# A change to a kernel

A Trainium2 kernel in raw Bass. Each change is traced through the code before it is run; then its result is given, and at the end why.

## The inputs

From the reference program:

~~~python
kernel_name = 'mk_xattn_ffn_d2_seqx_r4_8605e3'
~~~

The reference program's inputs, by name, type and shape:

~~~text
x: float32 [4, 512, 512]
ctx_1024: float32 [4, 64, 256]
mask_BxS2_bf1: bool [4, 64]
L0_xattn_Wq: float32 [512, 2048]
L0_xattn_Wk: float32 [256, 1024]
L0_xattn_Wv: float32 [256, 1024]
L0_xattn_Wo: float32 [2048, 512]
L0_ffn_gate_weight: float32 [8, 512]
L0_ffn_gate_up_weights: float32 [8, 704, 512]
L0_ffn_down_weights: float32 [8, 512, 352]
L0_ffn_shared_gate_up: float32 [1408, 512]
L0_ffn_shared_down: float32 [512, 704]
L1_xattn_Wq: float32 [512, 2048]
L1_xattn_Wk: float32 [256, 2048]
L1_xattn_Wv: float32 [256, 2048]
L1_xattn_Wo: float32 [2048, 512]
L1_xattn_gq: float32 [128]
L1_xattn_gk: float32 [128]
L1_ffn_gate_w: float32 [8, 512]
L1_ffn_w1: float32 [8, 352, 512]
L1_ffn_w2: float32 [8, 352, 512]
L1_ffn_w3: float32 [8, 512, 352]
L1_ffn_sw1: float32 [704, 512]
L1_ffn_sw2: float32 [704, 512]
L1_ffn_sw3: float32 [512, 704]
~~~

## The kernel

This version passes the check below. Parts that the changes do not touch are left out, as marked.

~~~python
from contextlib import ExitStack
import concourse.bass as bass
from concourse import mybir
ALU = mybir.AluOpType
ACT = mybir.ActivationFunctionType
F32 = mybir.dt.float32
F32R = mybir.dt.float32r
I32 = mybir.dt.int32
U8 = mybir.dt.uint8
AX = mybir.AxisListType.X
P = 128
B, T, D = 4, 512, 512
KC = D // P
NT = B * T // P
TB = T // P
H, DH, S, CD = 16, 128, 64, 256
HS = H * S
BS = B * S
CC = CD // P
HG = 4
# ... lines 21 to 23 left out
E, F = 8, 352
NJ = 2
FC = -(-F // P)
LAP = FC * P - F
MAX_BLOCKS = (2 * NT * P + E * (P - 1)) // P
# ... lines 29 to 31 left out
MASKED = -(2.0 ** 100)
assert ZERO_BLOCKS * (NT - TB + 1) == MAX_BLOCKS
assert NT == 2 * E
def after(eng, sem, value):
    if not isinstance(value, int) or value > 0:
        eng.wait_ge(sem, value)
class Chain:
    def __init__(self, eng, sem):
        self.eng, self.sem, self.n = eng, sem, 0
    def __call__(self, ins):
        self.n += 1
        ins.then_inc(self.sem, 1)
        self.eng.wait_ge(self.sem, self.n)
def names(ctx, nc, tag):
    def sb(name, shape, dt=F32):
        return ctx.enter_context(nc.sbuf_tensor(f"{tag}_{name}", shape, dt))
    def ps(name, shape, dt=F32):
        return ctx.enter_context(nc.psum_tensor(f"{tag}_{name}", shape, dt))
    sems = []
    def sem(name):
        sems.append(nc.alloc_semaphore(f"{tag}_{name}"))
        return sems[-1]
# ... lines 54 to 57 left out
    ctx.callback(release)
    return sb, ps, sem
def matmul3(pe, out, hi_w, lo_w, hi_x, lo_x, start, stop):
# ... lines 61 to 87 stand in the diff
            ksq = sb("ksq", [P, GK, BS])
            krs = sb("krs", [P, GK, BS])
# ... lines 90 to 98 stand in the diff
        s_vproj = sem("vproj")
        s_sq = sem("sq")
# ... lines 101 to 116 left out
        wk_v = wk.rearrange("(c p) n -> p c n", p=P)
        wv_v = wv.rearrange("(c p) n -> p c n", p=P)
        wq_v = wq_t.rearrange("(h d) n -> d h n", d=DH)
        wo_v = wo.rearrange("(h d) n -> d h n", d=DH)
        block = ctx.enter_context(nc.Block())
        def groups(eng, step):
            for g in range(NG):
# ... lines 124 to 137 stand in the diff
            for par in range(2):
                sp.sem_inc(s_vstored[par], STORES)
            if NG > 2:
                sp.wait_ge(s_vproj, 1)
                load_kv(2, 0)
            early(sp)
            def step(g, par, i, last):
# ... lines 145 to 147 left out
                for half in range(2):
                    heads = slice(half * HG // 2, (half + 1) * HG // 2)
                    sp.wait_ge(s_vcopy, HG * g + heads.stop + 1)
# ... lines 151 to 153 left out
                    for b in STORED:
                        sp.dma_start(v_d[b, bass.ds(g * HG + heads.start, HG // 2)].rearrange("h s n -> s h n"),
                                     v_st[(b % 2) * S:(b % 2 + 1) * S, par, b // 2, heads]).then_inc(
                                         s_vstored[par], 16)
                if last >= 2:
                    sp.wait_ge(s_aunit, HG * (g + 1))
                    sp.wait_ge(s_vunit, HG * (g + 1))
# ... lines 161 to 165 left out
        def _(pe):
            pe.wait_ge(s_ctx, 16)
            def project(g, par, i):
                pe.wait_ge(s_wkv[par], 32 * (i + 1))
# ... lines 170 to 182 stand in the diff
                if normed:
                    if g == 0:
                        pe.wait_ge(s_g, 1)
                    pe.wait_ge(s_sq, 2 * (g + 1))
                    for h in range(GK):
                        mm = pe.matmul(k_ps[:, h, 0:BS], ones[:], ksq[:, h, :], start=True, stop=True)
                    mm.then_inc(s_ss, 1)
            def units(g, par, some):
                for u in some:
                    pe.wait_ge(s_vcopy, HG * g + u + 1)
                    h = u // rep
                    for p in range(2):
                        mm = pe.matmul(unit_ps[:, 0, p * 512:(p + 1) * 512], vT[:, par, h, p * P:(p + 1) * P],
                                       wo_sb[:, par, u, :], start=True, stop=True)
                    mm.then_inc(s_vunit, 1)
                    if u % rep == 0:
                        pe.wait_ge(s_k, GK * (g + 1) + h + 1)
                    pe.wait_ge(s_acopy, HG * g + u + 1)
                    for c in range(KC):
                        mm = pe.matmul(unit_ps[:, 1, c * BS:(c + 1) * BS], wq_sb[:, par, u, c * P:(c + 1) * P],
                                       kT[:, par, h, :], start=True, stop=True)
                    mm.then_inc(s_aunit, 1)
# ... lines 205 to 217 left out
        def _(act):
# ... lines 219 to 240 left out
            def stores(g, par, half):
                heads = half * HG // 2
                act.wait_ge(s_acopy, HG * g + heads + HG // 2 + 1)
                for b in STORED:
                    act.dma_start(a_d[b].rearrange("p (c n) -> p c n", c=KC)[
                        :, :, bass.ds((g * HG + heads) * S, HG // 2 * S)],
                                  a_st[:, par, :, b, heads * S:(heads + HG // 2) * S]).then_inc(s_astored[par], 16)
# ... lines 248 to 266 left out
        def _(dve):
            dve.sem_inc(s_vcopy, 1)
            dve.sem_inc(s_k, GK)
            dve.sem_inc(s_v, 1)
# ... lines 271 to 277 stand in the diff
                dve.memset(maskcol[:], 1.0).then_inc(s_maskcol, 1)
            if normed:
                dve.sem_inc(s_rs, 1)
                dve.tensor_tensor(g_sb[:], gq_sb[:], gk_sb[:], ALU.mult).then_inc(s_g, 1)
            def projected(g, par):
                dve.wait_ge(s_kproj, g + 1)
                if normed:
                    dve.tensor_scalar(kT[:, par], k_ps[:, :, 0:BS], g_sb[:, 0:1], None, ALU.mult).then_inc(s_sq, 1)
                else:
                    dve.tensor_copy(kT[:, par], k_ps[:, :, 0:BS]).then_inc(s_k, GK)
                dve.wait_ge(s_vproj, g + 1)
                dve.tensor_copy(vT[:, par], v_ps[:, :, 0:BS]).then_inc(s_v, 1)
            def normalise(g, par, heads):
                if normed:
                    dve.wait_ge(s_root, g + 1)
                    for h in heads:
                        dve.reciprocal(krs[:, h], krs[:, h]).then_inc(s_rec, 1)
                        dve.wait_ge(s_rec, GK * g + h + 1)
                        dve.tensor_tensor(kT[:, par, h], kT[:, par, h], krs[:, h], ALU.mult).then_inc(s_k, 1)
# ... lines 297 to 299 left out
            def v_copies(g, par, some):
                for u in some:
                    dve.wait_ge(s_vunit, HG * g + u + 1)
# ... lines 303 to 305 left out
                    dve.tensor_tensor(v_st[:, par, :, u, :], unit_ps[:, 0, :].rearrange("p (a n) -> p a n", a=2),
                                      maskcol[:].unsqueeze(2).to_broadcast([P, 2, D]), ALU.mult).then_inc(s_vcopy, 1)
# ... lines 308 to 325 left out
        def _(pool):
            if mask is not None:
# ... lines 328 to 336 stand in the diff
    dve.memset(carrier, 0.0)
    dve.bn_aggr(mv, stats).then_inc(sem, 1)
    dve.wait_ge(sem, count + 2)
    dve.tensor_scalar(mv[:, 1:2], mv[:, 1:2], EPS, None, ALU.add).then_inc(sem, 1)
def tiles(eng, step, unrolled=False):
# ... lines 342 to 346 left out
    with eng.Fori(0, B - 1) as b:
        for j in range(1, TB + 1):
            step(TB * b + j, j % TB, b + j // TB, TB)
    for t in range(TB * (B - 1) + 1, NT):
        step(t, t % TB, B - 1, NT - t)
# ... lines 352 to 358 stand in the diff
        NB = 1 if normed else 2
        a_hi = [sb(f"a_hi{i}", [P, KC, HS], F32R) for i in range(NB)]
# ... lines 361 to 369 left out
        power = sb("power", [P, 1])
        x_hi = sb("x_hi", [P, 2, KC, P], F32R)
# ... lines 372 to 378 stand in the diff
        p_lo = sb("p_lo", [P, NQ, P], F32R)
        y, xn2 = y2[:, 0], y2[:, 1]
        mv2 = sb("mv2", [P, 2])
        rstd2 = sb("rstd2", [P, 1])
        if normed:
            wq_hi = sb("wq_hi", [P, KC, H * DH], F32R)
            wq_lo = sb("wq_lo", [P, KC, H * DH], F32R)
            qsq = sb("qsq", [P, 512])
            ssq = sb("ssq", [P, H])
            rq = sb("rq", [P, H])
        if zero_rows is not None:
# ... lines 390 to 399 stand in the diff
        pt_ps = ps("pt_ps", [P, NQ, P])
        o_ps = ps("o_ps", [P, D])
        NQG = H * DH // 512
        a_raw3 = a_raw[:].rearrange("p (c n) -> p c n", c=KC)
        v_raw3 = v_raw[:].rearrange("p (q n) -> p q n", q=NQ)
        made = lambda i: i + 1 if normed else (0, 2, 1, 3).index(i) + 1
# ... lines 406 to 449 left out
        s_mask = sem("mask")
        s_bias = sem("bias")
# ... lines 452 to 455 left out
        def _(sp):
# ... lines 457 to 466 left out
            if mask is not None:
                sp.dma_start(mask_u8[:], mask.rearrange("(o b) s -> o (b s)", o=1)).then_inc(s_mask, 16)
# ... lines 469 to 473 left out
            if kept:
# ... lines 475 to 480 stand in the diff
                        s_x[(j + 3) % TB], 16)
# ... lines 482 to 504 left out
                sp.dma_start(x_out[bass.ds(t * P, P), :], y).then_inc(s_store, 16)
# ... lines 506 to 513 left out
        def _(pe):
            def transposes(t):
                pe.wait_ge(s_xn, t + 1)
                pe.wait_ge(s_xlo, t + 1)
                for c in range(KC):
                    mm = pe.transpose(xt_ps[:, c, :], xn[:, c * P:(c + 1) * P], ident[:])
                mm.then_inc(s_xt, 1)
            def queries(t, j):
                pe.wait_ge(s_xlo, t + 2)
                for n in range(NQG):
# ... lines 524 to 526 left out
                    for c in range(KC):
                        mm = matmul3(pe, q_ps[:, n % 2, :], x_hi[:, j % 2, c, :], x_lo[:, j % 2, c, :],
# ... lines 529 to 531 left out
            def scores(t, j, b, half):
# ... lines 533 to 538 left out
                cols = slice(half * 512, (half + 1) * 512)
                for c in range(KC):
                    mm = matmul3(pe, out, x_hi[:, j % 2, c, :], x_lo[:, j % 2, c, :], a_hi[buf(b)][:, c, cols],
                                 a_lo[buf(b)][:, c, cols], c == 0, c == KC - 1 and mask is None)
                if mask is not None:
                    mm = pe.matmul(out, ones[:], bias[:, b:b + 1, :].to_broadcast([P, H // 2, S]),
                                   start=False, stop=True)
                mm.then_inc(s_scores, 1)
            def prob_transposes(t):
                pe.wait_ge(s_prob, t + 1)
                pe.wait_ge(s_plo, t + 1)
                for q in range(NQ):
                    mm = pe.transpose(pt_ps[:, q, :], p_sb[:, 2 * q:2 * q + 2, :].rearrange("p a s -> p (a s)"),
                                      ident[:])
                mm.then_inc(s_pt, 1)
            def outputs(t, j, b):
                pe.wait_ge(s_plo, t + 2)
                pe.wait_ge(s_y, t + 1)
                for q in range(NQ):
                    if j == 0 and q % (NQ // 2) == 0:
                        pe.wait_ge(s_vlo[q // (NQ // 2)], 2 * (b + 1))
                    mm = matmul3(pe, o_ps[:], p_hi[:, q, :], p_lo[:, q, :], v_hi[buf(b)][:, q, :],
# ... lines 561 to 586 left out
        def _(act):
# ... lines 588 to 663 left out
        def _(dve):
# ... lines 665 to 723 left out
            def step(t, j, b, left):
# ... lines 725 to 744 left out
                if not normed and b + 1 < B:
# ... lines 746 to 749 left out
            norm_end(0, 0)
# ... lines 751 to 765 stand in the diff
                                  ALU.subtract).then_inc(s_wqlo[0], 1)
# ... lines 767 to 788 left out
        def _(pool):
# ... lines 790 to 854 left out
            if zero_rows is not None:
# ... lines 856 to 860 left out
RANK_STEP = NT + 1
# ... lines 862 to 868 stand in the diff
def first_step(v):
# ... lines 870 to 880 left out
STAGE_AT = {RANK_STEP + 2: (3, 4), RANK_STEP + 3: (5, 6, 7), RANK_STEP + 4: (8, 9), RANK_STEP + 5: (10, 11, 12),
# ... lines 882 to 888 stand in the diff
        slot = sb("slot", [P, 2, NT], I32)
# ... lines 890 to 893 left out
        row_weight = sb("row_weight", [P, MAX_BLOCKS])
# ... lines 895 to 901 stand in the diff
        d_lo = sb("d_lo", [P, FC, D], F32R)
# ... lines 903 to 906 left out
        act_gate = sb("act_gate", [P, F])
        hidden = sb("hidden", [P, F])
        hT = sb("hT", [P, FC, P], F32R)
        hT_lo = sb("hT_lo", [P, FC, P], F32R)
        staged = sb("staged", [P, STAGED, D + NOTES])
        rank_code = sb("rank_code", [P, E])
        block_start = sb("block_start", [P, MAX_BLOCKS])
        count_i = sb("count_i", [P, E], I32)
        earlier_r = sb("earlier_r", [P, P], F32R)
# ... lines 916 to 922 stand in the diff
        scratch = w_gu[:, SECOND_SLOT].rearrange("p c n -> p (c n)")
        taken = [0]
        def temporary(*shape):
            size = 1
            for k in shape:
# ... lines 928 to 966 left out
        s_reset = sem("reset")
# ... lines 968 to 976 stand in the diff
        s_const = sem("const")
# ... lines 978 to 982 left out
        s_guhi = sem("guhi")
        s_gulo = [sem(f"gulo{i}") for i in range(2)]
# ... lines 985 to 989 left out
        s_gate = sem("gate")
# ... lines 991 to 1004 left out
        block = ctx.enter_context(nc.Block())
        full = (FC - 1) * P
        def row_tile(a, m):
            return a[m * P:(m + 1) * P, :]
        def raw_gu(e, c):
            if isinstance(e, int):
                return w_gu[:, e, c].rearrange("p (k n) -> p k n", k=2)
            return w_gu[:, bass.ds(e, 1), c].rearrange("p e (k n) -> p (e k) n", k=2)
        def raw_d(e, j):
            if isinstance(e, int):
                return w_d[:, e, j]
            return w_d[:, bass.ds(e, 1), j].rearrange("p e n -> p (e n)")
# ... lines 1017 to 1020 left out
        def all_scattered(eng):
            for m in range(NT - STAGED, NT):
                eng.wait_ge(*scattered(m))
        class Expert:
            def __init__(self, eng):
                self.eng, self.known = eng, {}
            def __call__(self, v):
                if v < 2:
                    return (FIRST_SLOT, SECOND_SLOT)[v]
                k = v - 2
# ... lines 1031 to 1037 stand in the diff
                eng.wait_ge(s_lap, 1)
                eng.wait_ge(s_rawd, 32)
            elif v == 1 and what == 0:
                eng.wait_ge(s_lap, 2)
                eng.wait_ge(s_second, 48)
# ... lines 1043 to 1049 stand in the diff
                sp.dma_start(src[:, n % 2], row_tile(xn_d, tile_at(n))).then_inc(s_src[n % 2], 16)
            def load_residual(n):
# ... lines 1052 to 1054 left out
                sp.dma_start(res[:, n % 2], row_tile(x_in if n < STEP_F else x_mid, m)).then_inc(s_res[n % 2], 16)
            def load_down(e, s, w):
                sp.dma_start(w_d[:, e, 0:FC - 1], dn[w, 0:full].rearrange("(j p) n -> p j n", p=P)).then_inc(s, 16)
                sp.dma_start(w_d[LAP:P, e, FC - 1], dn[w, full:F]).then_inc(s, 16)
            def load_expert(e):
                sp.dma_start(w_gu[:, e], gu[e]).then_inc(s_experts, 16)
                load_down(e, s_experts, e)
            def load_staged(m):
# ... lines 1063 to 1065 left out
                sp.dma_start(staged[:, i, 0:D], row_tile(xn_d, m)).then_inc(s_staged[i], 16)
# ... lines 1067 to 1069 left out
            def weights(n):
                if n == 0:
                    sp.dma_start(w_gu[:, SECOND_SLOT], gu[E + 1]).then_inc(s_second, 16)
# ... lines 1073 to 1080 left out
            def last_expert(n):
# ... lines 1082 to 1086 left out
                if late == 2:
                    sp.wait_ge(s_dlo, 2 * FC)
                    load_down(SECOND_SLOT, s_experts, SECOND_SLOT)
            def step(n):
# ... lines 1091 to 1095 left out
                if n < STEP_E:
                    sp.wait_ge(s_y, n + 1)
                    sp.dma_start(row_tile(x_mid if n < STEP_F else x_out, tile_at(n)), y[:, n % 2]).then_inc(
# ... lines 1099 to 1106 left out
                if n == RESET_STEP:
                    sp.dma_start(row_tile(x_out, NT), row_tile(x_in, 0)).then_inc(s_spare, 16)
                k = n - NOTE_STEP
                if 0 <= k < 3:
                    all_scattered(sp)
                    sp.dma_start(sorted_notes[:, k * NOTE_BLOCKS:(k + 1) * NOTE_BLOCKS], block_notes(k)).then_inc(
# ... lines 1113 to 1123 stand in the diff
            for n in range(STEP_E):
# ... lines 1125 to 1130 stand in the diff
                pe.wait_ge(s_src[m % 2], 16 * (m // 2 + 1))
                after(pe, s_xT, m)
                after(pe, s_xTl, m)
                for c in range(KC):
                    mm = pe.transpose(xt_ps[:, c, :], src[:, m % 2, c * P:(c + 1) * P], ident[:])
# ... lines 1136 to 1154 stand in the diff
                pe.wait_ge(s_either, 1)
                pe.matmul(rank_ps, earlier_r[:], either_r[:], start=True, stop=False)
                pe.matmul(rank_ps, ones_r[:], before_r[:, 0:NT, :], start=False, stop=True).then_inc(s_ht, 1)
                pe.matmul(count_ps, ones_r[:], before_r[:, NT, :], start=True, stop=True).then_inc(s_rank, 1)
            def hidden_transposes(n):
# ... lines 1160 to 1162 left out
                for j in range(FC):
                    f0 = min(j * P, F - P)
                    mm = pe.transpose(ht_ps[:, j, :], hidden[:, f0:f0 + P], ident[:])
                if n == RANK_STEP:
                    ranks_product()
                else:
                    mm.then_inc(s_ht, 1)
            def down(n):
# ... lines 1171 to 1175 left out
                for j in range(FC):
                    if v is not None:
                        pe.wait_ge(s_dlo, FC * v + j + 1)
                    mm = matmul3(pe, y_ps[:, n % 2, :], hT[:, j, :], hT_lo[:, j, :], d_hi[:, j, :], d_lo[:, j, :],
                                 j == 0, j == FC - 1)
                    mm.then_inc(s_d_used, 1)
# ... lines 1182 to 1188 stand in the diff
                if n + 1 < STEPS:
                    gate_up(n + 1, range(1))
# ... lines 1191 to 1193 left out
                if n + 1 < STEPS:
                    gate_up(n + 1, range(1, KC))
                down(n)
        @block.scalar
        def _(act):
# ... lines 1199 to 1203 left out
            def load_rows(n):
                act.wait_ge(s_xt, n - 1)
                if routed(n):
                    all_scattered(act)
                    rows = row_tile(sorted_d, n - STEP_E)[:, 0:D]
                else:
                    rows = row_tile(xn_d, tile_at(n))
                act.dma_start(src[:, n % 2], rows).then_inc(s_src[n % 2], 16)
            def gate_high():
                act.wait_ge(s_gatew, 16)
                act.activation(gu_hi[:, :, :, F:F + GL], gate_sb[:].rearrange("p c (k e) -> p c k e", k=2),
                               ACT.Copy).then_inc(s_gatehi, 1)
            def gu_high(v, c):
                weights_loaded(act, v, c)
                if v > 0:
                    act.wait_ge(s_gu_used, KC * (first_step(v) - 1) + c + 1)
                act.activation(gu_hi[:, c, :, 0:F], raw_gu(expert(v), c), ACT.Copy).then_inc(s_guhi, 1)
            def d_high(v):
                weights_loaded(act, v, "d")
                for j in range(FC):
                    if v > 0:
                        act.wait_ge(s_d_used, FC * (first_step(v) - 1) + j + 1)
# ... lines 1226 to 1230 left out
            def silu(n):
                act.wait_ge(s_gu_used, KC * (n + 1))
                after(act, s_h, n)
                act.activation(act_gate[:], gu_ps[:, n % 2, 0, 0:F], ACT.Silu).then_inc(s_gate, 1)
            def hidden_copy(n):
                act.wait_ge(s_ht, n + 1)
                after(act, s_d_used, FC * n)
                act.activation(hT[:], ht_ps[:, 0:FC], ACT.Copy).then_inc(s_hT, 1)
# ... lines 1239 to 1242 left out
            def rows_result(n):
                act.wait_ge(s_d_used, FC * (n + 1))
                k = n - STEP_E
                if k == 0:
                    act.wait_ge(s_weights, 1)
                if k < 2:
# ... lines 1249 to 1261 stand in the diff
            for n in range(STEPS):
                v_gu, v_d = fresh(n + 2), fresh(n + 1)
                if v_gu is not None:
                    gu_high(v_gu, 0)
                hidden_copy(n)
                if v_gu is not None:
# ... lines 1268 to 1287 left out
        def _(dve):
            expert = Expert(dve)
            chain = Chain(dve, s_step)
            def rows_low(m):
                dve.wait_ge(s_xT, m + 1)
                dve.tensor_tensor(xT_lo[:, m % 2], xt_ps[:], xT[:, m % 2].bitcast(F32), ALU.subtract).then_inc(
                    s_xTl, 1)
            def gate_low():
                dve.wait_ge(s_gatehi, 1)
                dve.tensor_tensor(gu_lo[:, :, :, F:F + GL], gate_sb[:].rearrange("p c (k e) -> p c k e", k=2),
# ... lines 1298 to 1304 stand in the diff
                e = expert(v)
                for j in range(FC):
                    dve.wait_ge(s_dhi, FC * v + j + 1)
                    dve.tensor_tensor(d_lo[:, j], raw_d(e, j), d_hi[:, j].bitcast(F32), ALU.subtract).then_inc(
                        s_dlo, 1)
            def product(n):
                dve.wait_ge(s_gate, n + 1)
                after(dve, s_ht, n)
                dve.tensor_tensor(hidden[:], act_gate[:], gu_ps[:, n % 2, 1, 0:F], ALU.mult).then_inc(s_h, 1)
            def hidden_low(n):
                dve.wait_ge(s_hT, n + 1)
                dve.tensor_tensor(hT_lo[:], ht_ps[:, 0:FC], hT[:].bitcast(F32), ALU.subtract).then_inc(s_hTl, 1)
# ... lines 1317 to 1325 left out
            def route_first():
                dve.wait_ge(s_logits, NT)
                dve.wait_ge(s_const, 6)
                dve.wait_ge(s_gulo[0], 4)
# ... lines 1330 to 1385 left out
            def row_weights():
# ... lines 1387 to 1390 left out
                chain(dve.tensor_tensor(block_code[:], block_code[:], sorted_notes[:, :, 2], ALU.mult))
                chain(dve.tensor_tensor(row_weight[:], row_weight[:], block_code[:], ALU.add))
                chain(dve.tensor_copy(row_token[:], sorted_notes[:, :, 3]))
                dve.sem_inc(s_weights, 1)
            def result(n):
                dve.wait_ge(s_res[n % 2], 16 * (n // 2 + 1))
# ... lines 1397 to 1407 stand in the diff
                v_gu, v_d = fresh(n + 2), fresh(n + 1)
                hidden_low(n)
                if v_gu is not None:
                    gu_low(v_gu, 1)
                if n + 2 < STEPS:
                    rows_low(n + 2)
# ... lines 1414 to 1439 left out
        def _(pool):
# ... lines 1441 to 1452 stand in the diff
                      allow_small_or_imprecise_dtypes=True).then_inc(s_const, 1)
            pool.memset(ones, 1.0).then_inc(s_const, 1)
            pool.wait_ge(s_const, 3)
            pool.affine_select(out=earlier, in_=ones, compare_op=ALU.is_gt, fill=0.0, base=0,
                               pattern=[[1, P]], channel_multiplier=-1).then_inc(s_const, 1)
# ... lines 1458 to 1464 stand in the diff
            pool.iota(blank[:, :, NOTES - 1], [[0, NOTE_BLOCKS]], base=NT * P, channel_multiplier=1,
# ... lines 1466 to 1468 left out
            gu_low(1)
# ... lines 1470 to 1481 left out
            def add_rows(k):
                pool.wait_ge(s_ye, k + 1)
                after(pool, s_add, 16 * k)
                pool.indirect_dma_start(out=x_out, out_offset=bass.IndirectOffsetOnAxis(
                    ap=row_token[:, k:k + 1], axis=0), in_=y[:, k % 2], in_offset=None, compute_op=ALU.add).then_inc(
                        s_add, 16)
            for k in range(MAX_BLOCKS):
# ... lines 1489 to 1494 left out
                    add_rows(k - 3)
# ... lines 1496 to 1502 stand in the diff
        return nc.dram_tensor(name, shape, F32, kind="Internal").ap()
    x = ins["x"].rearrange("b t d -> (b t) d")
    sorted_d = dram("sorted_rows", (MAX_BLOCKS * P, D + NOTES))
    a_d = dram("a", (B, P, KC * HS))
    v_d = dram("v", (B, H, S, D))
    x1, x2, x4, x5 = (dram(f"x{i}", (B * T, D)) for i in (1, 2, 4, 5))
    x3 = dram("x3", (B * T + P, D))
    xn_d = dram("xn", (B * T, D))
    with ExitStack() as whole:
        sb, ps, sem = names(whole, nc, "all")
        ident = sb("ident", [P, P])
# ... lines 1514 to 1525 stand in the diff
                    s_wqraw = [sem(f"wqraw{i}") for i in range(PARTS)] if wq is not None else None
                    tiles_x = attention.enter_context(nc.sbuf_tensor(f"x{layer}_tiles", [P, TB, D], F32))
                    def early(sp):
                        if layer == 1:
                            sp.wait_ge(s_add[0], 16 * MAX_BLOCKS)
                        for t in range(TB):
                            sp.dma_start(tiles_x[:, t], x_in[t * P:(t + 1) * P, :]).then_inc(s_x[t], 16)
                        if wq is not None:
                            for n in range(PARTS):
                                sp.dma_start(wq_staged(a_raw, v_raw, n), wq.rearrange("(c p) n -> p c n", p=P)[
# ... lines 1536 to 1550 stand in the diff
    from concourse.bass_utils import run_bass_kernel_spmd as run
    a = {k: np.asarray(v) for k, v in inputs.items()}
    def chunks(w):
        return np.swapaxes(w.reshape(w.shape[:-2] + (KC, P, w.shape[-1])), -3, -2)
    def gate_up(experts, shared_gate, shared_up):
        halves = np.concatenate([shared_gate.reshape(NJ, F, D), shared_up.reshape(NJ, F, D)], axis=1)
        return chunks(np.swapaxes(np.concatenate([experts, halves], axis=0), 1, 2))
# ... lines 1558 to 1560 left out
    data = {
        "x": a["x"], "ctx_t": a["ctx_1024"].reshape(BS, CD).T, "mask": a["mask_BxS2_bf1"],
        "ident": np.eye(P, dtype=np.float32),
        "wk0": a["L0_xattn_Wk"], "wv0": a["L0_xattn_Wv"], "wq_t0": a["L0_xattn_Wq"].T, "wo0": a["L0_xattn_Wo"],
        "wk1": a["L1_xattn_Wk"], "wv1": a["L1_xattn_Wv"], "wq_t1": a["L1_xattn_Wq"].T, "wo1": a["L1_xattn_Wo"],
        "wq1": a["L1_xattn_Wq"], "gq": a["L1_xattn_gq"], "gk": a["L1_xattn_gk"],
# ... lines 1567 to 1574 left out
    arrays, ins = {}, {}
    for name, value in data.items():
        value = np.ascontiguousarray(value)
        arrays[f"in_{name}"] = value
        ins[name] = nc.dram_tensor(f"in_{name}", value.shape, mybir.dt.from_np(value.dtype), kind="ExternalInput").ap()
# ... lines 1580 to 1582 left out
~~~

## The check

Each version is built for the chip and then run in the instruction-level simulator with its race detector on. The run must end, and the outputs must be finite and agree with the reference within bounds. A version can fail by a data race, a semaphore race, a deadlock, NaN or inf, wrong values, a read of memory that it has not written, or a refusal by the build. The simulator fills memory that was never written with NaN and refuses most reads of bytes that still belong to an earlier tile.

## Change 1, to the kernel above

~~~diff
--- before.py
+++ after.py
@@ -61,27 +61,37 @@
     pe.matmul(out, hi_w, hi_x, start=start, stop=False)
     pe.matmul(out, hi_w, lo_x, start=False, stop=False)
     return pe.matmul(out, lo_w, hi_x, start=False, stop=stop)
-def prep(nc, tag, kv_heads, ctx_t, wk, wv, wq_t, wo, gq, gk, mask, a_d, v_d, early, kept=None):
-    normed = gq is not None
+PREP_SIZE = 4 * CC * (BS + 2 * HG * DH)
+PREP_AT = 229344 - 4 * E * KC * 2 * F
+def load_group(sp, first, ctx_t, wk, wv, s_group):
+    cols = first[1].shape[2]
+    sp.dma_start(first[0][:], ctx_t.rearrange("(c p) n -> p c n", p=P)).then_inc(s_group[0], 16)
+    for to, of in zip(first[1:], (wk, wv)):
+        sp.dma_start(to[:], of.rearrange("(c p) n -> p c n", p=P)[:, :, 0:cols]).then_inc(s_group[1], 16)
+def prep(nc, tag, kv_heads, ctx_t, wk, wv, wq_t, wo, gq, gk, mask, a_d, v_d, early, gk_pair, first, s_group,
+         loaded, kept=None):
+    normed = mask is None
     rep = H // kv_heads
     GK = HG // rep
     cols = GK * DH
     with ExitStack() as ctx:
         sb, ps, sem = names(ctx, nc, tag)
-        ctx_sb = sb("ctx", [P, CC, BS])
-        wk_sb = sb("wk", [P, 2, CC, cols])
-        wv_sb = sb("wv", [P, 2, CC, cols])
+        ctx_sb = first[0]
+        wk_sb = [first[1], sb("wk", [P, CC, cols])]
+        wv_sb = [first[2], sb("wv", [P, CC, cols])]
         wq_sb = sb("wq", [P, 2, HG, D])
         wo_sb = sb("wo", [P, 2, HG, D])
         kT = sb("kT", [P, 2, GK, BS])
         vT = sb("vT", [P, 2, GK, BS])
+        skip = PREP_AT + PREP_SIZE - nc.sbuf_base
+        assert PREP_SIZE <= skip
+        sb("skip", [P, skip // 4])
         a_st = sb("a_st", [P, 2, KC, B, HG * S])
         v_st = sb("v_st", [P, 2, 2, HG, D])
         maskcol = sb("maskcol", [P, 2])
         mask_u8 = sb("mask_u8", [P, 2], U8)
         if normed:
-            gq_sb = sb("gq", [P, 1])
-            gk_sb = sb("gk", [P, 1])
+            gq_sb, gk_sb = gk_pair
             g_sb = sb("g", [P, 1])
             eps = sb("eps", [P, 1])
             ones = sb("ones", [P, P])
@@ -90,9 +100,8 @@
         k_ps = ps("k_ps", [P, GK, 256])
         v_ps = ps("v_ps", [P, GK, 256])
         unit_ps = ps("unit_ps", [P, 2, 1024])
-        s_ctx = sem("ctx")
-        s_small = sem("small")
-        s_wkv = [sem(f"wkv{i}") for i in range(2)]
+        s_ctx, s_small = s_group[0], s_group[2]
+        s_wkv = [s_group[1], sem("wkv1")]
         s_wqo = [sem(f"wqo{i}") for i in range(2)]
         s_g = sem("g")
         s_kproj = sem("kproj")
@@ -124,14 +133,14 @@
                 step(g, g % 2, g // 2, NG - 1 - g)
         @block.sync
         def _(sp):
-            sp.dma_start(ctx_sb[:], ctx_t.rearrange("(c p) n -> p c n", p=P)).then_inc(s_ctx, 16)
             def load_kv(g, par):
-                sp.dma_start(wk_sb[:, par], wk_v[:, :, bass.ds(g * cols, cols)]).then_inc(s_wkv[par], 16)
-                sp.dma_start(wv_sb[:, par], wv_v[:, :, bass.ds(g * cols, cols)]).then_inc(s_wkv[par], 16)
+                sp.dma_start(wk_sb[par][:], wk_v[:, :, bass.ds(g * cols, cols)]).then_inc(s_wkv[par], 16)
+                sp.dma_start(wv_sb[par][:], wv_v[:, :, bass.ds(g * cols, cols)]).then_inc(s_wkv[par], 16)
             def load_qo(g, par):
                 sp.dma_start(wo_sb[:, par], wo_v[:, bass.ds(g * HG, HG), :]).then_inc(s_wqo[par], 16)
                 sp.dma_start(wq_sb[:, par], wq_v[:, bass.ds(g * HG, HG), :]).then_inc(s_wqo[par], 16)
-            load_kv(0, 0)
+            if not loaded:
+                load_group(sp, first, ctx_t, wk, wv, s_group)
             load_qo(0, 0)
             load_kv(1, 1)
             load_qo(1, 1)
@@ -170,13 +179,13 @@
                 pe.wait_ge(s_k, GK * (g + 1))
                 for h in range(GK):
                     for c in range(CC):
-                        mm = pe.matmul(k_ps[:, h, 0:BS], wk_sb[:, par, c, h * DH:(h + 1) * DH], ctx_sb[:, c, :],
+                        mm = pe.matmul(k_ps[:, h, 0:BS], wk_sb[par][:, c, h * DH:(h + 1) * DH], ctx_sb[:, c, :],
                                        start=(c == 0), stop=(c == CC - 1))
                 mm.then_inc(s_kproj, 1)
                 pe.wait_ge(s_v, g + 1)
                 for h in range(GK):
                     for c in range(CC):
-                        mm = pe.matmul(v_ps[:, h, 0:BS], wv_sb[:, par, c, h * DH:(h + 1) * DH], ctx_sb[:, c, :],
+                        mm = pe.matmul(v_ps[:, h, 0:BS], wv_sb[par][:, c, h * DH:(h + 1) * DH], ctx_sb[:, c, :],
                                        start=(c == 0), stop=(c == CC - 1))
                 mm.then_inc(s_vproj, 1)
             def key_sums(g):
@@ -271,7 +280,8 @@
             if normed:
                 dve.memset(ones[:], 1.0)
                 dve.memset(eps[:], EPS)
-            dve.wait_ge(s_small, 32)
+            if mask is not None:
+                dve.wait_ge(s_small, 32)
             if mask is not None:
                 dve.tensor_copy(maskcol[:], mask_u8[:]).then_inc(s_maskcol, 1)
             else:
@@ -328,9 +338,9 @@
                 for p in range(2):
                     pool.dma_start(mask_u8[:, p:p + 1], mask[2 * p:2 * p + 2, :].rearrange("b (s o) -> (b s) o", o=1)
                                    ).then_inc(s_small, 16)
-            else:
-                pool.dma_start(gq_sb[:], gq.rearrange("(d o) -> d o", o=1)).then_inc(s_small, 16)
-                pool.dma_start(gk_sb[:], gk.rearrange("(d o) -> d o", o=1)).then_inc(s_small, 16)
+                for to, of in zip(gk_pair, (gq, gk)):
+                    pool.dma_start(to[:], of.rearrange("(d o) -> d o", o=1)).then_inc(s_group[3], 16)
+                pool.wait_ge(s_group[3], 32)
 def moments(dve, sem, count, x, stats, mv, carrier):
     dve.bn_stats(stats, x).then_inc(sem, 1)
     dve.wait_ge(sem, count + 1)
@@ -352,7 +362,7 @@
 def wq_staged(a_raw, v_raw, n):
     return (a_raw, v_raw)[n // 2][:, n % 2 * KC * 512:(n % 2 + 1) * KC * 512].rearrange("p (c n) -> p c n", c=KC)
 def attend(nc, tag, x, s_x, a_raw, v_raw, s_wqraw, x_in, x_out, xn_out, a_d, v_d, mask, ident, s_ident, y2,
-           zero_rows=None, kept=False):
+           zero_rows=None, kept=False, ahead=None):
     normed = s_wqraw is not None
     with ExitStack() as ctx:
         sb, ps, sem = names(ctx, nc, tag)
@@ -372,7 +382,8 @@
         x_lo = sb("x_lo", [P, 2, KC, P], F32R)
         top = sb("top", [P, H])
         z = sb("z", [P, H, S])
-        p_sb = sb("p", [P, H, S])
+        p_sb = z
+        z_flat = z[:].rearrange("p h s -> p (h s)")
         total = sb("total", [P, H])
         recip = sb("recip", [P, H])
         p_hi = sb("p_hi", [P, NQ, P], F32R)
@@ -390,10 +401,10 @@
             zeros = sb("zeros", [P, D + NOTES])
         if mask is not None:
             mask_u8 = sb("mask_u8", [1, BS], U8)
-            maskf = sb("maskf", [1, B, S])
-            bias_f = sb("bias_f", [P, B, S])
+            bias_f = z_flat[:, 0:BS].rearrange("p (b s) -> p b s", b=B)
+            maskf = z_flat[0:1, BS:2 * BS]
+            one_f = z_flat[:, 2 * BS:2 * BS + P]
             bias = sb("bias", [P, B, S], F32R)
-            one_f = sb("one_f", [P, P])
             ones = sb("ones", [P, P], F32R)
         xt_ps = ps("xt_ps", [P, KC, P])
         s_ps = ps("s_ps", [P, H, S])
@@ -475,6 +486,7 @@
                 for i in range(PARTS):
                     sp.sem_inc(s_araw[i], 16)
                     sp.sem_inc(s_vraw[i], 16)
+            ahead(sp)
             def step(t, j, b, left):
                 if left >= 4 and not (isinstance(t, int) and t == 0):
                     sp.dma_start(x[:, (j + 3) % TB], x_in[bass.ds((t + 3) * P, P), :]).then_inc(
@@ -751,15 +763,15 @@
             if normed:
                 dve.sem_inc(s_qsum, 1)
             if mask is not None:
-                dve.memset(one_f[:], 1.0).then_inc(s_bias, 1)
-                dve.memset(bias_f[:], 0.0).then_inc(s_bias, 1)
+                dve.memset(one_f, 1.0).then_inc(s_bias, 1)
+                dve.memset(bias_f, 0.0).then_inc(s_bias, 1)
                 dve.wait_ge(s_mask, 16)
-                dve.tensor_copy(maskf[:].rearrange("o b s -> o (b s)"), mask_u8[:]).then_inc(s_bias, 1)
+                dve.tensor_copy(maskf, mask_u8[:]).then_inc(s_bias, 1)
                 dve.wait_ge(s_bias, 3)
-                dve.tensor_copy(ones[:], one_f[:]).then_inc(s_bias, 1)
-                dve.tensor_scalar(bias_f[0:1], maskf[:], -MASKED, MASKED, ALU.mult, ALU.add).then_inc(s_bias, 1)
+                dve.tensor_copy(ones[:], one_f).then_inc(s_bias, 1)
+                dve.tensor_scalar(z_flat[0:1, 0:BS], maskf, -MASKED, MASKED, ALU.mult, ALU.add).then_inc(s_bias, 1)
                 dve.wait_ge(s_bias, 5)
-                dve.tensor_copy(bias[:], bias_f[:]).then_inc(s_bias, 1)
+                dve.tensor_copy(bias[:], bias_f).then_inc(s_bias, 1)
             def wq_low(n):
                 dve.wait_ge(s_wqhi, n + 1)
                 dve.tensor_tensor(wq_part(wq_lo, n), wq_raw(n), wq_part(wq_hi, n).bitcast(F32),
@@ -862,7 +874,8 @@
 GL = E // 2
 LAST_V = MAX_BLOCKS + 1
 REMOVED = -(2.0 ** 120)
-FIRST_SLOT, SECOND_SLOT = E - 2, E - 1
+FIRST_SLOT, SECOND_SLOT = E - 1, E - 2
+START_ORDER = (1, 2, 3, 0)
 STAGED = 3
 NOTES = 4
 NOTE_BLOCKS = MAX_BLOCKS // 3
@@ -882,7 +895,8 @@
             RANK_STEP + 6: (13, 14), RANK_STEP + 7: (15,)}
 RESET_STEP, NOTE_STEP = 4, RANK_STEP + 8
 assert NOTE_BLOCKS * 3 == MAX_BLOCKS
-def feed_forward(nc, tag, x_in, x_mid, x_out, xn_d, gate_t, sorted_d, gu, dn, ident, s_ident, y, s_add, last):
+def feed_forward(nc, tag, x_in, x_mid, x_out, xn_d, gate_t, sorted_d, gu, dn, ident, s_ident, y, s_add, gate_sb, s_gatew,
+                 s_first, ahead):
     with ExitStack() as ctx:
         sb, ps, sem = names(ctx, nc, tag)
         weight = sb("weight", [P, 2, NT])
@@ -895,7 +909,6 @@
         row_token = sb("row_token", [P, MAX_BLOCKS], I32)
         block_expert = sb("block_expert", [1, MAX_BLOCKS], I32)
         logits = sb("logits", [P, NT, E])
-        gate_sb = sb("gate", [P, KC, E])
         gu_hi = sb("gu_hi", [P, KC, 2, F + GL], F32R)
         gu_lo = sb("gu_lo", [P, KC, 2, F + GL], F32R)
         d_hi = sb("d_hi", [P, FC, D], F32R)
@@ -916,7 +929,7 @@
         ones_r = sb("ones_r", [P, P], F32R)
         either_r = sb("either_r", [P, NT, E], F32R)
         before_r = sb("before_r", [P, NT + 1, E], F32R)
-        w_gu = sb("w_gu", [P, E, KC, 2 * F])
+        w_gu = ctx.enter_context(nc.sbuf_tensor(f"{tag}_w_gu", [P, E, KC, 2 * F], F32, side="right"))
         w_d = sb("w_d", [P, E, FC, D])
         ones = staged[:, 0, 0:P]
         earlier = staged[:, 1, 0:P]
@@ -968,9 +981,8 @@
         s_notes = sem("notes")
         s_weights = sem("weights")
         s_spare = sem("spare")
-        s_rawgu = [sem(f"rawgu{c}") for c in range(KC)]
+        s_rawgu = sem("rawgu")
         s_rawd = sem("rawd")
-        s_gatew = sem("gatew")
         s_second = sem("second")
         s_experts = sem("experts")
         s_lap = sem("lap")
@@ -1031,7 +1043,8 @@
                 if k not in self.known:
                     if not self.known:
                         self.eng.wait_ge(s_blocks, 1)
-                    self.known = {k: self.eng.value_load(block_expert[0:1, k:k + 1], min_val=0, max_val=E - 1)}
+                    self.known = {k: self.eng.value_load(block_expert[0:1, k:k + 1], min_val=k // NT,
+                                                         max_val=E - 1)}
                 return self.known[k]
         def weights_loaded(eng, v, what):
             if v == 0 and what == "d":
@@ -1043,7 +1056,7 @@
             elif v == 2 and what == 0:
                 eng.wait_ge(s_experts, 48 * E + 16)
             elif v == 0:
-                eng.wait_ge(s_rawgu[what], 16)
+                eng.wait_ge(s_rawgu if what == 0 else s_first, 16)
         @block.sync
         def _(sp):
             def load_rows(n):
@@ -1113,11 +1126,8 @@
                         s_notes, 16)
                 last_expert(n)
             load_rows(0)
-            for c in range(KC):
-                sp.dma_start(w_gu[:, FIRST_SLOT, c], gu[E][:, c]).then_inc(s_rawgu[c], 16)
-                if c == 0:
-                    sp.dma_start(gate_sb[:], gate_t.rearrange("(c p) e -> p c e", p=P)).then_inc(s_gatew, 16)
-                    load_rows(1)
+            load_rows(1)
+            sp.dma_start(w_gu[:, FIRST_SLOT, 0], gu[E][:, 0]).then_inc(s_rawgu, 16)
             load_down(FIRST_SLOT, s_rawd, E)
             for n in range(2):
                 load_residual(n)
@@ -1125,6 +1135,10 @@
                 step(n)
             for par in range(2):
                 sp.wait_ge(s_store[par], 16 * NT)
+            if ahead is not None:
+                for i in range(2):
+                    sp.wait_ge(s_gulo[i], 2 * (NT + 2))
+                ahead(sp)
         @block.tensor
         def _(pe):
             def transposes(m):
@@ -1136,19 +1150,20 @@
                 mm.then_inc(s_xt, 1)
             def gate_up(n, chunks):
                 v = fresh(n)
-                if 0 in chunks:
+                if 0 in chunks or n == 0:
                     pe.wait_ge(s_xTl, n + 1)
                     after(pe, s_gate, n - 1)
                     after(pe, s_h, n - 1)
                 width = F + GL if n < NT else F
-                if n == 0 and 0 in chunks:
+                if n == 0:
                     pe.wait_ge(s_gatelo, 1)
                 for c in chunks:
                     if v is not None:
-                        pe.wait_ge(s_gulo[c % 2], 2 * v + c // 2 + 1)
+                        pe.wait_ge(s_gulo[c % 2], 2 * v + (START_ORDER.index(c) // 2 if n == 0 else c // 2) + 1)
+                    first, last = (START_ORDER[0], START_ORDER[-1]) if n == 0 else (0, KC - 1)
                     for k in range(2):
                         mm = matmul3(pe, gu_ps[:, n % 2, k, 0:width], xT[:, n % 2, c, :], xT_lo[:, n % 2, c, :],
-                                     gu_hi[:, c, k, 0:width], gu_lo[:, c, k, 0:width], c == 0, c == KC - 1)
+                                     gu_hi[:, c, k, 0:width], gu_lo[:, c, k, 0:width], c == first, c == last)
                     mm.then_inc(s_gu_used, 1)
             def ranks_product():
                 pe.wait_ge(s_const, 6)
@@ -1182,7 +1197,7 @@
             pe.wait_ge(s_ident, 16)
             transposes(0)
             transposes(1)
-            gate_up(0, range(KC))
+            gate_up(0, START_ORDER)
             for n in range(STEPS):
                 if n == RANK_STEP + 1:
                     pe.wait_ge(s_ranked, 1)
@@ -1249,13 +1264,15 @@
                     act.wait_ge(s_store[n % 2], 16 * NT)
                 after(act, s_add, 16 * (k - 1))
                 act.activation(y[:, n % 2], y_ps[:, n % 2], ACT.Copy, scale=row_weight[:, k:k + 1]).then_inc(s_ye, 1)
+            gate_high()
+            for c in START_ORDER[:3]:
+                gu_high(0, c)
             rows_copy(0)
             load_rows(2)
+            gu_high(0, START_ORDER[3])
             rows_copy(1)
             load_rows(3)
-            gate_high()
-            for c in range(KC):
-                gu_high(0, c)
+            act.activation(act_gate[:, 0:1], gate_sb[:, 0, 0:1], ACT.Silu)
             logits_copy(0)
             silu(0)
             d_high(0)
@@ -1298,7 +1315,7 @@
                                   gu_hi[:, :, :, F:F + GL].bitcast(F32), ALU.subtract).then_inc(s_gatelo, 1)
             def gu_low(v, c):
                 e = expert(v)
-                dve.wait_ge(s_guhi, KC * v + c + 1)
+                dve.wait_ge(s_guhi, KC * v + (START_ORDER.index(c) if v == 0 else c) + 1)
                 dve.tensor_tensor(gu_lo[:, c, :, 0:F], raw_gu(e, c), gu_hi[:, c, :, 0:F].bitcast(F32),
                                   ALU.subtract).then_inc(s_gulo[1], 1)
             def d_low(v):
@@ -1397,11 +1414,11 @@
                 dve.wait_ge(s_d_used, FC * (n + 1))
                 after(dve, s_store[n % 2], 16 * (n // 2))
                 dve.tensor_tensor(y[:, n % 2], res[:, n % 2], y_ps[:, n % 2], ALU.add).then_inc(s_y, 1)
-            rows_low(0)
-            rows_low(1)
             gate_low()
             gu_low(0, 1)
             gu_low(0, 3)
+            rows_low(0)
+            rows_low(1)
             product(0)
             d_low(0)
             for n in range(STEPS):
@@ -1441,12 +1458,12 @@
             expert = Expert(pool)
             def gu_low(v):
                 e = expert(v)
-                for c in range(0, KC, 2):
-                    pool.wait_ge(s_guhi, KC * v + c + 1)
+                for c in (2, 0) if v == 0 else (0, 2):
+                    pool.wait_ge(s_guhi, KC * v + (START_ORDER.index(c) if v == 0 else c) + 1)
                     pool.tensor_tensor(gu_lo[:, c, :, 0:F], raw_gu(e, c), gu_hi[:, c, :, 0:F].bitcast(F32),
                                        ALU.subtract).then_inc(s_gulo[0], 1)
+            gu_low(0)
             pool.memset(w_d[0:LAP, FIRST_SLOT, FC - 1, :], 0.0).then_inc(s_lap, 1)
-            gu_low(0)
             pool.iota(rank_code[:], [[-1, E]], base=E, channel_multiplier=0,
                       allow_small_or_imprecise_dtypes=True).then_inc(s_const, 1)
             pool.iota(block_start[:], [[P, MAX_BLOCKS]], base=0, channel_multiplier=0,
@@ -1458,7 +1475,7 @@
             pool.tensor_copy(ones_r[:], ones).then_inc(s_const, 1)
             pool.wait_ge(s_const, 5)
             pool.tensor_copy(earlier_r[:], earlier).then_inc(s_const, 1)
-            pool.memset(w_d[0:LAP, 0:FIRST_SLOT, FC - 1, :], 0.0)
+            pool.memset(w_d[0:LAP, 0:SECOND_SLOT, FC - 1, :], 0.0)
             pool.memset(w_d[0:LAP, SECOND_SLOT, FC - 1, :], 0.0).then_inc(s_lap, 1)
             pool.memset(blank[:], 0.0).then_inc(s_blank, 1)
             pool.wait_ge(s_blank, 1)
@@ -1496,7 +1513,7 @@
                 gu_low(k + 2)
             for k in range(MAX_BLOCKS - 3, MAX_BLOCKS):
                 add_rows(k)
-            if last:
+            if ahead is None:
                 pool.wait_ge(s_add, 16 * MAX_BLOCKS)
 def program(nc, ins, out):
     def dram(name, shape):
@@ -1514,12 +1531,24 @@
         s_ident = sem("ident")
         y = sb("y", [P, 2, D])
         s_add = [sem(f"add{i}") for i in range(2)]
+        gk_pair = [sb("gq", [P, 1]), sb("gk", [P, 1])]
+        s_gk = sem("gk")
+        first, s_group = [], []
+        for layer in range(2):
+            shapes = [[P, CC, BS]] + 2 * [[P, CC, HG * DH * (layer + 1) // 2]]
+            at = PREP_AT
+            first.append([])
+            for name, shape in zip(("ctx", "wk", "wv"), shapes):
+                first[-1].append(nc.alloc_sbuf_tensor_at(f"p{layer}_{name}0", shape, F32, offset=at))
+                at += 4 * shape[1] * shape[2]
+            s_group.append([sem(f"ctx{layer}"), sem(f"wkv{layer}"), sem(f"small{layer}"), s_gk])
         for layer, x_in, x_att, x_mid, x_out in ((0, x, x1, x2, x3), (1, x3, x4, x5, out)):
             w = lambda name: ins[f"{name}{layer}"]
-            mask, gq, gk, wq = (ins["mask"], None, None, None) if layer == 0 else (
-                None, ins["gq"], ins["gk"], ins["wq1"])
+            mask, wq = (ins["mask"], None) if layer == 0 else (None, ins["wq1"])
             s_x = [sem(f"x{layer}_{i}") for i in range(TB)]
             with ExitStack() as ctx:
+                gate_sb = ctx.enter_context(nc.sbuf_tensor(f"m{layer}_gate", [P, KC, E], F32))
+                s_gatew, s_first = sem(f"gatew{layer}"), sem(f"first{layer}")
                 with ExitStack() as attention:
                     a_raw = attention.enter_context(nc.sbuf_tensor(f"a_raw{layer}", [P, KC * HS], F32))
                     v_raw = attention.enter_context(nc.sbuf_tensor(f"v_raw{layer}", [P, NQ * D], F32))
@@ -1536,15 +1565,22 @@
                                     :, :, n * 512:(n + 1) * 512]).then_inc(s_wqraw[n], 16)
                         if layer == 0:
                             sp.dma_start(ident[:], ins["ident"]).then_inc(s_ident, 16)
-                    prep(nc, f"p{layer}", 8 * (layer + 1), ins["ctx_t"], w("wk"), w("wv"), w("wq_t"), w("wo"), gq, gk,
-                         mask, a_d, v_d, early,
+                    prep(nc, f"p{layer}", 8 * (layer + 1), ins["ctx_t"], w("wk"), w("wv"), w("wq_t"), w("wo"), ins["gq"], ins["gk"],
+                         mask, a_d, v_d, early, gk_pair, first[layer], s_group[layer], layer == 1,
                          kept=None if layer else (a_raw[:].rearrange("p (c n) -> p c n", c=KC),
                                                   v_raw[:].rearrange("p (q n) -> p q n", q=NQ)))
+                    raw = attention.enter_context(nc.sbuf_tensor(f"m{layer}_first", [P, KC - 1, 2 * F], F32,
+                                                                 side="right"))
+                    def ahead(sp):
+                        sp.dma_start(gate_sb[:], w("gate_t").rearrange("(c p) e -> p c e", p=P)).then_inc(s_gatew, 16)
+                        sp.dma_start(raw[:], w("gu")[E][:, 1:KC]).then_inc(s_first, 16)
                     attend(nc, f"t{layer}", tiles_x, s_x, a_raw, v_raw, s_wqraw, x_in,
                            x_att, xn_d, a_d, v_d, mask, ident, s_ident, y,
-                           zero_rows=sorted_d if layer == 0 else None, kept=layer == 0)
+                           zero_rows=sorted_d if layer == 0 else None, kept=layer == 0, ahead=ahead)
                 feed_forward(nc, f"m{layer}", x_att, x_mid, x_out, xn_d, w("gate_t"), sorted_d,
-                             w("gu"), w("dn"), ident, s_ident, y, s_add[layer], layer == 1)
+                             w("gu"), w("dn"), ident, s_ident, y, s_add[layer], gate_sb, s_gatew,
+                             s_first, None if layer else lambda sp: load_group(
+                                 sp, first[1], ins["ctx_t"], ins["wk1"], ins["wv1"], s_group[1]))
 def kernel(**inputs):
     import numpy as np
     import concourse.bacc as bacc
~~~

### Trace

1. Hunks in order.
 - `prep`: `ctx_sb` and the parity-0 `wk`/`wv` become fixed-address tensors `first`. Parity 1 gets its own tensors. A `skip` filler is added, and semaphores come from `s_group`.
 - `load_kv`, the PE operands and `load_group` follow that split.
 - DVE waits `s_small` only with a mask. Pool in layer 0 loads `gk_pair` and waits 32.
 - `attend`: `p_sb = z`; `bias_f`, `maskf`, `one_f` become views of `z`; `ahead(sp)` is added.
 - `feed_forward`: slots swap (7 first, 6 second), `w_gu` goes to the right side, `gate_sb` and chunks 1..3 arrive early, and the chunk order is (1,2,3,0).
 - `value_load` gets `min_val=k // NT`. SP's tail loads layer 1's group. ACT, DVE and Pool start-up is reordered, with a one-column Silu added.
 - `program`: the new allocations and closures.

2. Addresses. `w_gu` is 8*4*704*4 = 90112 bytes, so PREP_AT = 229344-90112 = 139232. PREP_SIZE = 4*2*(256+1024) = 10240. Layer 1 needs 2048+4096+4096 = 10240 exactly; layer 0 needs less. One expert slot is 11264 bytes, so the group lies wholly in slot 0. `raw` is 3*704*4 = 8448 bytes, starting at 220896 if the right side ends at 229344. Slot 7 starts at 139232+78848 = 218080, and its chunk 1 at 220896. They coincide.

3. Does `prep` fit in layer 1? Below the filler are ident 512, y 4096, a_raw 16384, v_raw 16384, tiles 8192, gate 128, about 45.7 KB. Add wk/wv 8192, wq/wo 32768, kT/vT 16384: about 103 KB of tensors, and even with the 16 KiB DMA scratch below 139232, so the assertion holds. After 149472 come a_st 32768 and v_st 32768, reaching 215008. ksq and krs take 8192 and ones 512, giving about 223.7 KB. It fits.

4. `attend` must now end below 220896. Layer 0: 131072 for the doubled hi/lo buffers, 45.7 KB below, 8192 for x_hi/x_lo, 12288 for z, p_hi, p_lo, plus zeros, bias and ones. That is about 201 KB of tensors, before the left-out allocations and the 16 KiB DMA scratch. Lines 361 to 369 are left out, so no exact total can be formed. About 6.5 KB was removed from this block. The same holds for the feed-forward: its total, left and right together, only moves by the two tiny g tensors.

5. Layer 0 start. `load_group` adds 16 to `s_group[0]` and 32 to `s_group[1]`. PE waits `s_ctx` 16 and `s_wkv[0]` 32 at i=0. The column count is 256 in layer 0 (GK=2) and 512 in layer 1 (GK=4), equal to `cols`. `load_kv(2, 0)` still waits `s_vproj` 1 before overwriting.

6. Layer 1 start. `loaded` is true; the DMAs were issued at the end of layer 0's feed-forward. Could they overwrite weights in use? SP waits `s_gulo[i]` at 2*(16+2) = 36, so v = 0..17 have finished on both DVE and Pool. ACT's high copies precede these through `s_guhi`. v=17 is block k=15. An expert has at most 2048 rows, or 16 blocks, so k>=16 belongs to expert 1 or later and k>=32 to expert 2 or later. `min_val=k // NT` states exactly that. Spare trailing blocks have k>=32; their expert value is computed in left-out lines. Layer 1's PE waits full counts, so the data is complete before use.

7. `gq`/`gk`: removing layer 1's `s_small` wait leaves DVE reading `gq_sb` without one. Pool's `pool.wait_ge(s_group[3], 32)` in layer 0 and the end of that block order the loads earlier. `normed = mask is None` is false in layer 0 and true in layer 1, as before.

8. Bias views: z has 1024 columns; bias_f takes 0..255, maskf 256..511, one_f 512..639, all disjoint. The memsets and mask copy raise `s_bias` to 3, the wait is 3, the next two reach 5, and the final copy makes 6. The mask matmul needs bias and ones, so scores(0) comes after all view reads provided PE's left-out wait covers 6, and z is written only from scores.

9. `p_sb = z`: can tile t+1's z write pass PE's read of tile t's probabilities in `prob_transposes`? The z writers and PE's step order are left out. If scores(t+1) is issued wholly before prob_transposes(t), a wait on scores alone would not protect it. `p_lo` and `p_hi` come from pt_ps, so PE is the only late reader. The printed lines show no violation, but this is a real open exposure.

10. Chunk order. ACT's high copies are 1,2,3,0, giving `s_guhi` 1,2,3,4. DVE waits 1 and 3; Pool waits 2 (c=2) and 4 (c=0). PE waits: c=1 gulo[1]>=1, c=2 gulo[0]>=1, c=3 gulo[1]>=2, c=0 gulo[0]>=2. These match the increments. Start is set on c=1 and stop on c=0, so the accumulation opens with its first issued matmul. Later v use the natural order; v=0 added the usual two increments to each semaphore.

11. Deadlock at start? ACT needs `s_gatew` and `s_first`, both issued in `attend`. Its rows_copy(0) needs PE transposes(0), which needs only src and ident. DVE's rows_low(0) follows gu_low(0,3), which needs guhi 3, produced before rows_copy(0). PE transposes(1) needs xT 1 and xTl 1, both reachable. Pool's gu_low(0) needs guhi 4, which ACT reaches after load_rows(2), needing `s_xt` 1. `s_lap` 1 comes afterwards, and ACT first needs it in d_high(0). No cycle.

12. `w_d` lap: memset 0:6, then slot 6, plus slot 7 first covers all eight slots. The loads write partitions 32..127, disjoint from 0..31.

13. The added Silu writes `act_gate[:, 0:1]`; silu(0) later overwrites it on the same engine with no wait tied to the first write. The Trainium skill's ScalarE queue is strict FIFO (PSUM page), and its measured hazards are read-after-write. No instruction reads the warm-up value. DVE's product(0) waits `s_gate` 1, raised by the later write. `gate_sb` is already awaited by gate_high. Whether a detector objects to two same-engine writes is the remaining doubt, since Pool waits between blank's memset and iota.

14. The scratch moves with SECOND_SLOT to slot 6 and has the same size; `route_first` still waits gulo[0] 4. SP's expert loads use partly left-out lines, and the printed ones use symbolic slots.

15. Weighing: the addresses, counts and expert bound agree in detail, and no printed line yields a certain fault. The open points are z reuse, the Silu overwrite and space. The riskiest new access is the group load into slot 0, closed by `sp.wait_ge(s_gulo[i], 2 * (NT + 2))` with the 16-block bound. A pass is expected; a data race is the likeliest alternative.

Verdict before the run: it passes the check (chance of passing: 73 in 100).

### Result

The version read memory that it had not written, or went out of bounds.

~~~text
RuntimeError: Attempt to read data for sbuf tensor m0_w_gu (id: 90) accessed memory that's potentially conflicting with
  - m0_first (line 1572, 
~~~

## Trying a fix

The message, cut after "(line 1572, ", refuses a read through m0_w_gu of bytes tied to m0_first. Step 2's coincidence is the fault: ahead writes gu[E] chunks 1 to 3 through raw at 220896, which is also w_gu slot FIRST_SLOT = 7, chunk 1 (139232 + 78848 + 2816). Then gu_high(0, 1), the first conversion in START_ORDER, reads them through raw_gu as w_gu. Equal addresses do not make one tensor: the bytes still belong to m0_first. ACT, DVE and Pool all take that path, in both layers. The repair must let every reader of these chunks use the tensor that the DMA wrote. Changing raw_gu covers all of them. The stack allocation ends with attention, so a fixed-address handle, made like first, carries the data, while a right-side tensor keeps the room. The group in slot 0 is already written and read through first[1].

~~~diff
--- before.py
+++ after.py
@@ -897,5 +897,5 @@
 assert NOTE_BLOCKS * 3 == MAX_BLOCKS
 def feed_forward(nc, tag, x_in, x_mid, x_out, xn_d, gate_t, sorted_d, gu, dn, ident, s_ident, y, s_add, gate_sb, s_gatew,
-                 s_first, ahead):
+                 s_first, first_gu, ahead):
     with ExitStack() as ctx:
         sb, ps, sem = names(ctx, nc, tag)
@@ -1020,4 +1020,6 @@
             return a[m * P:(m + 1) * P, :]
         def raw_gu(e, c):
+            if isinstance(e, int) and e == FIRST_SLOT and c > 0:
+                return first_gu[:, c - 1].rearrange("p (k n) -> p k n", k=2)
             if isinstance(e, int):
                 return w_gu[:, e, c].rearrange("p (k n) -> p k n", k=2)
@@ -1543,4 +1545,6 @@
                 at += 4 * shape[1] * shape[2]
             s_group.append([sem(f"ctx{layer}"), sem(f"wkv{layer}"), sem(f"small{layer}"), s_gk])
+        raws = [nc.alloc_sbuf_tensor_at(f"m{layer}_first", [P, KC - 1, 2 * F], F32,
+                                        offset=229344 - 4 * (KC - 1) * 2 * F) for layer in range(2)]
         for layer, x_in, x_att, x_mid, x_out in ((0, x, x1, x2, x3), (1, x3, x4, x5, out)):
             w = lambda name: ins[f"{name}{layer}"]
@@ -1570,6 +1574,7 @@
                          kept=None if layer else (a_raw[:].rearrange("p (c n) -> p c n", c=KC),
                                                   v_raw[:].rearrange("p (q n) -> p q n", q=NQ)))
-                    raw = attention.enter_context(nc.sbuf_tensor(f"m{layer}_first", [P, KC - 1, 2 * F], F32,
-                                                                 side="right"))
+                    raw = raws[layer]
+                    attention.enter_context(nc.sbuf_tensor(f"m{layer}_room", [P, KC - 1, 2 * F], F32,
+                                                           side="right"))
                     def ahead(sp):
                         sp.dma_start(gate_sb[:], w("gate_t").rearrange("(c p) e -> p c e", p=P)).then_inc(s_gatew, 16)
@@ -1580,5 +1585,5 @@
                 feed_forward(nc, f"m{layer}", x_att, x_mid, x_out, xn_d, w("gate_t"), sorted_d,
                              w("gu"), w("dn"), ident, s_ident, y, s_add[layer], gate_sb, s_gatew,
-                             s_first, None if layer else lambda sp: load_group(
+                             s_first, raw, None if layer else lambda sp: load_group(
                                  sp, first[1], ins["ctx_t"], ins["wk1"], ins["wv1"], s_group[1]))
 def kernel(**inputs):
~~~

The DMA and all readers of chunks 1 to 3 of v = 0 now name one tensor; chunk 0 and every later expert are written and read as w_gu. No stack space or wait changes. The fixed address relies on a right end of 229344, as PREP_AT does. The expert load that later overwrites slot 7 is guarded in left-out lines. The hidden risks are the reuse of z and the unsignalled warm-up Silu; a pass is still likelier than a second fault. Chance of passing: 76 in 100.

The patched version failed with a data race.

~~~text
RaceCondition: Single-core race (core 0)
WRITE(m0_act_gate) without proper synchronization with prior op WRITE(m0_act_gate) which is Activation instruction #146, but this WRITE is only synchronized with Activation instructions through #143.
Prior Instruction I-6992 : ACT Activation out=[dt.float32@m0_act_gate_set:[[352, 128], [1, 1]]] in=[dt.float32@m0_gate_set:[[32, 128], [1, 1]], 0, 1, 0] func=ActivationFunctionType.Silu 
Current Instruction I-6996 : ACT Activation wait:S[m0_gu_used]>=4 out=[dt.float32@m0_act_gate_set:[[352, 128], [1, 352]]] in=[dt.float32@m0_gu_ps_set:[[2048, 128], [1, 352]], 0, 1, 0] func=ActivationFunctionType.Silu  update:S[m0_gate]++1
~~~

### A second try, on top of the first

The run shows the first fault gone: the check passes the slot 7 reads and stops at the data race that step 13 left as its doubt. Instruction I-6992, Activation #146, is the added warm-up Silu, which writes act_gate[:, 0:1] and raises no semaphore. I-6996 is silu(0), which writes all 352 columns. Its wait, m0_gu_used >= 4, follows gate_high and the four gu_high conversions, all issued before the warm-up, so it orders silu(0) only after ACT instructions through #143. Queue order is not accepted as completion. A repair can make silu(0) wait for the warm-up's completion. A semaphore on the warm-up, awaited just before silu(0), does so, keeps the early table use and takes no space. Later silu(n) write act_gate after s_h, hence after a read of the previous result.

~~~diff
--- before.py
+++ after.py
@@ -983,4 +983,5 @@
         s_spare = sem("spare")
         s_rawgu = sem("rawgu")
+        s_warm = sem("warm")
         s_rawd = sem("rawd")
         s_second = sem("second")
@@ -1275,6 +1276,7 @@
             rows_copy(1)
             load_rows(3)
-            act.activation(act_gate[:, 0:1], gate_sb[:, 0, 0:1], ACT.Silu)
+            act.activation(act_gate[:, 0:1], gate_sb[:, 0, 0:1], ACT.Silu).then_inc(s_warm, 1)
             logits_copy(0)
+            act.wait_ge(s_warm, 1)
             silu(0)
             d_high(0)
~~~

The warm-up raises s_warm on completion, and the same engine waits for 1 before silu(0), so both writes are ordered. The warm-up precedes the wait in ACT's program and depends on nothing later, so no deadlock arises. One more semaphore is used, against three fewer from s_rawgu. Layer 0's attention ran through, which lessens the doubt over z; layer 1, the slot 7 overwrite and the group load remain untested. Chance of passing: 81 in 100.

The patched version passed the check.

The run confirms both edits together: the first gives the weights one owner without changing address, DMA or wait, and the second orders the two writes of `act_gate`, which cures the race. By the printed addresses and waits the first edit leaves the program on a chip the same and only removes the check's objection; the second adds a real wait. The patched version was not run on a chip. It gives up letting `silu(0)` be issued before the warm-up completes; sending that unused result to a small tensor of its own would need no wait. Layer 1's overlays passed as well.

## Why change 1 failed

The rule comes from the check's text: most reads are refused while their bytes still belong to an earlier tile. Before the change the weights were loaded and read as `w_gu`. By the addresses a chip would read the intended weights once `s_first` reaches 16, which the Trainium skill's DMA page treats as all data landed; no chip run shows it.

The second rule is the race detector's: off TensorE, two writes to the same bytes need synchronization even on one engine. Before the change `silu(0)` had no earlier write of `act_gate` to follow.

The trace in hindsight. Step 2 computed the decisive fact, "They coincide", and then asked nothing about it. Step 11 followed `s_first` to ACT only as a question of deadlock, not of which tensor the DMA wrote and which `raw_gu` read. With chunks 1..3 of the old load removed, that mismatch was visible in printed lines.

Step 13 found the second fault but leaned towards dismissing it, on queue order and on the later overwrite. The second run settled the doubt: queue order did not satisfy the detector. The step's own closing remark, that Pool waits between blank's memset and iota, pointed the right way.

Step 15 named the group load as the riskiest access, although it is written and read as `first[1]`, whereas the weights changed tensor. Its claim that no printed line yields a certain fault was false. Its open points on `z` and space brought no failure in the patched version.

To carry over. When a prefetch fills bytes under one tensor and a later scope reads them through another laid over the same address, check that writer and reader use the same tensor, since equal addresses and a completed semaphore do not satisfy this checker's ownership rule. When two instructions off TensorE write the same bytes, order the later after the completion of the earlier, even on one engine and even if nobody reads the first result, or give one of them its own bytes, since queue order there does not satisfy the race detector.
